# A change to a kernel

A Trainium2 kernel in Tile for eight cores. Each change is traced through the code before it is run; then its result is given, and at the end why.

## The inputs

From the reference program:

~~~python
kernel_name = 'mk_xattn_ffn_d1_seqx_r2_340537'
~~~

The reference program's inputs, by name, type and shape, before any split over the cores:

~~~text
x: bfloat16 [8, 512, 2048]
ctx_4096: bfloat16 [8, 512, 2048]
L0_ffn_W: bfloat16 [2048, 2048]
L0_ffn_bias: bfloat16 [2048]
L0_ffn_A: bfloat16 [16, 16, 2048]
L0_ffn_Bf: bfloat16 [16, 2048, 16]
L0_ffn_coeffs: bfloat16 [16]
L0_ffn_scales: bfloat16 [16]
~~~

## The kernel

This version passes the check below.

~~~python
import numpy as np
import concourse.bass as bass
import concourse.tile as tile
from concourse import mybir
from concourse.libnrt import (
    PhysicalAddress,
    get_dma_mask_from_physical,
    logical_to_physical_core_id,
)
BF = mybir.dt.bfloat16
FH = mybir.dt.float16
F32 = mybir.dt.float32
OP = mybir.AluOpType
ACT = mybir.ActivationFunctionType
ENG = mybir.EngineType
GROUPS = [list(range(8))]
P = 128
CORES = ("core_a", "core_b", "hbm")
def input_shard_spec():
    return {
        "x": (CORES, None, None),
        "ctx_4096": (CORES, None, None),
        "L0_ffn_W": (CORES, None),
        "L0_ffn_Bf": (None, CORES, None),
    }
def _bases():
    s = 1 / np.sqrt(512.0)
    ks = np.concatenate([[256], np.arange(1, 256)])[None, :]
    cyc, odd = 2 * np.pi * ks / 512, 2 * np.pi * (2 * np.arange(256)[None, :] + 1) / 1024
    j = np.arange(256)[:, None]
    h = np.where(j == 0, 0.5, 1.0)
    FC, FS, NC, NS = (s * f(w * (j - 255.5)) for w in (cyc, odd) for f in (np.cos, np.sin))
    KC, KS, KN, KM = (s * f(w * j) * h for w in (cyc, odd) for f in (np.cos, np.sin))
    FC[:, 0] = 0
    KS[:, 0] = 0
    dc = np.zeros((256, 128))
    dc[:, 0] = h[:, 0] / 1024
    last = np.zeros((128, 128))
    last[0, 0] = 0.5
    wr = np.where(ks.T == 256, 1.0, 2.0)
    t = np.arange(256)[None, :] + 0.5
    IC, IS = wr * np.cos(cyc.T * t), -wr * np.sin(cyc.T * t)
    IC[0] = 0
    HC, HS = np.cos(odd.T * t), -np.sin(odd.T * t)
    fold = lambda m: m.reshape(2, 128, -1).transpose(1, 0, 2).reshape(128, -1)
    fwd = np.concatenate([fold(m) for m in (FC, FS, KC, KS, dc)] + [last] + [fold(m) for m in (KN, KM, NC, NS)], 1)
    inv = np.concatenate([fold(m) for m in (IC, IS, IC / 2, IS / 2, HC, HS)], 1)
    eye = np.eye(128)
    eyes = np.concatenate([eye, eye, eye, -eye], 1)
    return (a.astype(np.float16) for a in (fwd, inv, eyes))
def kernel(tc, ins, outs):
    nc = tc.nc
    x, ctx = ins["x"], ins["ctx_4096"]
    W, A, Bf = ins["L0_ffn_W"], ins["L0_ffn_A"], ins["L0_ffn_Bf"]
    out = outs[0]
    fwd_np, inv_np, eyes_np = _bases()
    fwd_d = nc.inline_tensor(fwd_np, name="fwd_basis")
    inv_d = nc.inline_tensor(inv_np, name="inv_basis")
    eyes_d = nc.inline_tensor(eyes_np, name="eyes")
    NFW = fwd_np.shape[1]
    flip_d = nc.dram_tensor("flip", [256, 2048], FH)
    land = nc.dram_tensor("land", [4, 8, P * 2048], BF)
    from contextlib import ExitStack
    with ExitStack() as es:
        pool = lambda name, bufs=1, **k: es.enter_context(tc.sbuf_pool(name=name, bufs=bufs, **k))
        const = pool("const")
        keep = pool("keep")
        small = pool("small", 4)
        mid = pool("mid")
        dbl = pool("dbl", 2)
        tri = pool("tri", 3)
        quad = pool("quad", 4)
        ps = es.enter_context(tc.psum_pool(name="ps", bufs=2))
        xt = keep.tile([P, 4, 2048], BF, name="xt")
        x2 = xt[:].bitcast(FH)
        wall = keep.tile([P, 8, 16, 256], FH, name="wall")
        wmine = keep.tile([P, 16, 256], FH, name="wmine")
        fwd = const.tile([P, NFW], FH, name="fwd")
        inv = const.tile([P, 6, 2, 256], FH, name="inv")
        eyes = const.tile([P, 512], FH, name="eyes")
        vl = const.tile([P, 2048], BF, name="vl")
        eyeb = const.tile([P, P], BF, name="eyeb")
        bt = const.tile([P, 2, 256], FH, name="bt")
        eps = const.tile([P, 1], F32, name="eps")
        junk = const.tile([P, 1], F32, name="junk")
        avg = const.tile([P, P], FH, name="avg")
        mrow = const.tile([P, 256], FH, name="mrow")
        xi = const.tile([P, 2], mybir.dt.int32, name="xi")
        ki = const.tile([P, 2, 4], mybir.dt.int32, name="ki")
        ones = const.tile([1, P], FH, name="ones")
        yi = const.tile([P, 2], mybir.dt.int32, name="yi")
        mv1 = const.tile([P, 4, 2], F32, name="mv1")
        rs1 = const.tile([P, 4], F32, name="rs1")
        wa = wall[:, 0:2].rearrange("p a j o -> p (a j o)").bitcast(BF).rearrange("p (i d) -> p i d", i=4)
        jk = wall[:, 2, 0:8].rearrange("p j o -> p (j o)")
        tt, ts = nc.vector.tensor_tensor, nc.vector.tensor_scalar
        at = bass.IndirectOffsetOnAxis
        order, first_order = ExitStack(), ExitStack()
        order.enter_context(tc.manual_schedule(engines={ENG.PE, ENG.Activation, ENG.DVE}))
        first_order.enter_context(tc.manual_schedule(engines={ENG.Pool, ENG.SP}))
        nc.vector.memset(eps[:], 1e-5)
        nc.vector.memset(avg[:], -1 / 2048.0)
        nc.vector.memset(ones[:], 1.0)
        nc.scalar.activation(junk[:], eps[:], ACT.Sqrt)
        nc.gpsimd.iota(xi[:], pattern=[[-P, 2]], base=511, channel_multiplier=-1)
        for j in range(2):
            nc.sync.dma_start(out=xt[:, j, :], in_=x[0, j * P : (j + 1) * P, :])
            last_x = nc.gpsimd.indirect_dma_start(out=xt[:, 2 + j, :], out_offset=None, in_=x[0], in_offset=at(ap=xi[:, j : j + 1], axis=0))
        nc.gpsimd.iota(ki[:], pattern=[[-P * 4, 2], [1, 4]], base=1020, channel_multiplier=-4)
        nc.gpsimd.iota(yi[:], pattern=[[-P, 2]], base=255, channel_multiplier=-1)
        kts = []
        def load_ctx(c):
            kt = dbl.tile([P, 4, 512], BF, name="kt")
            first = nc.sync.dma_start(out=kt[:, 0:2, :], in_=ctx[0, 255:511, c * 512 : (c + 1) * 512].rearrange("(j p) f -> p j f", p=P))
            for j in range(2):
                nc.gpsimd.indirect_dma_start(
                    out=kt[:, 2 + j, :],
                    out_offset=None,
                    in_=ctx[0].rearrange("r (c f) -> (r c) f", c=4),
                    in_offset=at(ap=ki[:, j, c : c + 1], axis=0),
                )
            nc.sync.dma_start(out=vl[:, c * 512 : (c + 1) * 512], in_=ctx[0, 511, c * 512 : (c + 1) * 512].partition_broadcast(P))
            kts.append(kt)
            return first
        load_ctx(0)
        nc.gpsimd.dma_start(out=fwd[:, 0:2432], in_=fwd_d[:, 0:2432])
        nc.gpsimd.dma_start(out=inv[:, 0:2], in_=inv_d[:, 0:1024].rearrange("p (m t f) -> p m t f", m=2, t=2))
        tc.add_manual_dep(
            load_ctx(1).ins,
            last_x.ins.name,
            mybir.DependencyInfo(mybir.DependencyClass.Sync, mybir.DependencyReason.DATA),
            reason="x first",
        )
        nc.gpsimd.dma_start(out=fwd[:, 2432:NFW], in_=fwd_d[:, 2432:NFW])
        bfl = small.tile([P, 2, 256], BF, name="bfl", bufs=1)
        cw = small.tile([P, 2, 2], BF, name="cw", bufs=1)
        wv = small.tile([P, 2], F32, name="wv", bufs=1)
        def load_weights():
            nc.sync.dma_start(out=eyes[:], in_=eyes_d[:, :])
            nc.sync.dma_start(out=wa[:, 0:2, :], in_=W[:, :].rearrange("(h p) d -> p h d", p=P))
            for h in range(2):
                nc.sync.dma_start(
                    out=bfl[:, h, :].rearrange("p (e r) -> p e r", e=16),
                    in_=Bf[:, h * P : (h + 1) * P, :].rearrange("e o r -> o e r"),
                )
                for i, nm in enumerate(("L0_ffn_coeffs", "L0_ffn_scales")):
                    src = ins[nm][h * 8 : (h + 1) * 8].unsqueeze(1).unsqueeze(2).to_broadcast([8, 16, 1])
                    nc.sync.dma_start(out=cw[:, h, i : i + 1], in_=src)
            nc.sync.dma_start(out=wa[:, 2:4, :], in_=A[:, :, :].rearrange("e r d -> (e r) d").rearrange("(h p) d -> p h d", p=P))
            nc.sync.dma_start(out=inv[:, 2:6], in_=inv_d[:, 1024:3072].rearrange("p (m t f) -> p m t f", m=4, t=2))
        FC, FS, KC, KS, KN, KM, NC, NS = range(8)
        fb = lambda m, t, f: fwd[:, m * 512 + (m >= 4) * 384 + t * 256 + f * P :][:, 0:P]
        IC, IS, GC, GS, HC, HS = range(6)
        vl2 = vl[:].bitcast(FH)
        def dft(dst, m, src, extra=()):
            pt = ps.tile([P, 2, 512], F32, name="dftps", tag="a")
            for f in range(2):
                mms = [(fb(m, t, f), src[:, t, :]) for t in range(2)] + (list(extra) if f == 0 else [])
                for i, (a, b) in enumerate(mms):
                    nc.tensor.matmul(pt[:, f, :], lhsT=a, rhs=b, start=(i == 0), stop=(i == len(mms) - 1))
            nc.scalar.copy(dst, pt[:])
        KF, K, QF, Q, S = ([None] * 4 for _ in range(5))
        def k_fold(c, eng, parts=range(3)):
            cs = slice(c * 512, (c + 1) * 512)
            kt = kts[c]
            if 0 in parts:
                KF[c] = mid.tile([P, 2, 512], FH, name="ke"), kt[:, 0:2, :].bitcast(FH)
            ke, ko = KF[c]
            if 0 in parts:
                eng.tensor_tensor(out=ke[:], in0=kt[:, 0:2, :], in1=kt[:, 2:4, :], op=OP.add)
            if 1 in parts:
                eng.tensor_tensor(out=ko, in0=kt[:, 0:2, :], in1=kt[:, 2:4, :], op=OP.subtract)
            if 2 in parts:
                eng.tensor_tensor(out=ke[:], in0=ke[:], in1=vl2[:, cs].unsqueeze(1).to_broadcast([P, 2, 512]), op=OP.subtract)
        def k_cyc(c):
            ke, ko = KF[c]
            K[c] = kc, ks = tri.tile([P, 4, 512], FH, name="kc"), tri.tile([P, 4, 512], FH, name="ks")
            dft(kc[:, 0:2], KC, ke)
            const_part = [(fwd[:, 2048 + t * P : 2176 + t * P], ke[:, t, :]) for t in range(2)]
            const_part.append((fwd[0:1, 2304:2432], vl2[0:1, c * 512 : (c + 1) * 512]))
            dft(ks[:, 0:2], KS, ko, const_part)
        def k_odd(c):
            (ke, ko), (kc, ks) = KF[c], K[c]
            dft(kc[:, 2:4], KN, ke)
            dft(ks[:, 2:4], KM, ko)
        def q_fold(c):
            cs = slice(c * 512, (c + 1) * 512)
            xn = mid.tile([P, 4, 512], FH, name="xn")
            qe = mid.tile([P, 2, 512], FH, name="qe")
            QF[c] = qe, xn[:, 0:2, :]
            for j in range(4):
                ts(out=xn[:, j, :], in0=xt[:, j, cs], scalar1=mv1[:, j, 0:1], scalar2=rs1[:, j : j + 1], op0=OP.subtract, op1=OP.mult)
            tt(out=qe[:], in0=xn[:, 0:2, :], in1=xn[:, 2:4, :], op=OP.add)
            tt(out=xn[:, 0:2, :], in0=xn[:, 0:2, :], in1=xn[:, 2:4, :], op=OP.subtract)
        def q_dft(c):
            qe, qo = QF[c]
            Q[c] = qc, qs = mid.tile([P, 2, 512], FH, name="qc"), mid.tile([P, 2, 512], FH, name="qs")
            dft(qc[:], FC, qe)
            dft(qs[:], FS, qo)
        def cross(c):
            (qc, qs), (kc, ks) = Q[c], K[c]
            S[c] = s = mid.tile([P, 2, 2, 512], FH, name="S")
            tt(out=s[:, 0], in0=qc[:], in1=kc[:, 0:2], op=OP.mult)
            tt(out=s[:, 1], in0=qc[:], in1=ks[:, 0:2], op=OP.mult)
            tt(out=qc[:], in0=qs[:], in1=ks[:, 0:2], op=OP.mult)
            tt(out=qs[:], in0=qs[:], in1=kc[:, 0:2], op=OP.mult)
            tt(out=s[:, 0], in0=s[:, 0], in1=qc[:], op=OP.add)
            tt(out=s[:, 1], in0=s[:, 1], in1=qs[:], op=OP.subtract)
        scs = {}
        def corr(c, ct):
            cp = ps.tile([P, 2, 256], F32, name="cp", tag="corr")
            for m in range(2):
                for f in range(2):
                    nc.tensor.matmul(cp[:, m, :], lhsT=S[c][:, m, f, ct * P : (ct + 1) * P], rhs=inv[:, IC + m, f, :], start=(f == 0), stop=(f == 1))
            eo = dbl.tile([P, 2, 256], F32, name="eo")
            nc.scalar.copy(eo[:], cp[:])
            sc = quad.tile([P, 2, 257], F32, name="sc")
            scs[c, ct] = sc
            flat = sc[:].rearrange("p a b -> p (a b)")
            pool_tt = nc.gpsimd.tensor_tensor
            pool_tt(out=flat[:, 1:256], in0=eo[:, 0, 0:255], in1=eo[:, 1, 0:255], op=OP.add)
            pool_tt(out=flat[:, 257:512], in0=eo[:, 0, 1:256], in1=eo[:, 1, 1:256], op=OP.subtract)
            pool_tt(out=flat[:, 512:513], in0=eo[:, 0, 255:256], in1=eo[:, 1, 255:256], op=OP.add)
            pool_tt(out=flat[:, 0:1], in0=eo[:, 0, 0:1], in1=eo[:, 1, 0:1], op=OP.subtract)
        wns = {}
        def top(c, cts):
            ws = []
            for ct in cts:
                m8, n8 = small.tile([P, 8], F32, name="m8"), small.tile([P, 8], F32, name="n8")
                nm = small.tile([P, 2], F32, name="nm")
                ex = quad.tile([P, 2, 256], FH, name="ex")
                rest = dbl.tile([P, 2, 256], F32, name="rest")
                wns[c, ct] = ex, nm
                ws.append((scs[c, ct][:, :, 0:256], m8, n8, nm, ex, rest))
            for cp, m8, n8, nm, ex, rest in ws:
                nc.vector.max(out=m8[:], in_=cp)
            for cp, m8, n8, nm, ex, rest in ws:
                ts(out=nm[:, 0:1], in0=m8[:, 0:1], scalar1=-1.0, scalar2=None, op0=OP.mult)
                nc.scalar.activation(ex[:], cp, ACT.Exp, bias=nm[:, 0:1], scale=1.0)
            for cp, m8, n8, nm, ex, rest in ws:
                nc.vector.match_replace(out=rest[:], in_to_replace=m8[:], in_values=cp, imm_value=-3.0e38)
            for cp, m8, n8, nm, ex, rest in ws:
                nc.vector.max(out=n8[:], in_=rest[:])
            for cp, m8, n8, nm, ex, rest in ws:
                nc.vector.scalar_tensor_tensor(out=ex[:], in0=cp, scalar=n8[:, 3:4], in1=ex[:], op0=OP.is_ge, op1=OP.mult, accum_out=nm[:, 1:2])
            for cp, m8, n8, nm, ex, rest in ws:
                nc.vector.reciprocal(nm[:, 1:2], nm[:, 1:2])
        def top_scale(c, ct):
            ex, nm = wns[c, ct]
            nc.scalar.mul(ex[:], ex[:], nm[:, 1:2])
        WF = [None] * 4
        def w_fold(c, ct):
            if ct == 0:
                WF[c] = mid.tile([P, 4, 512], FH, name="wf")
            wn = wns[c, ct][0]
            wp = ps.tile([P, 4, P], F32, name="wp", tag="corr")
            for t in range(2):
                o2 = wp[:, 2 * t : 2 * t + 2, :]
                for h in range(2):
                    nc.tensor.matmul(o2, lhsT=wn[:, h, t * P : (t + 1) * P], rhs=eyes[:, h * 256 : (h + 1) * 256], start=(h == 0), stop=(h == 1))
            nc.scalar.copy(WF[c][:, :, ct * P : (ct + 1) * P], wp[:])
        WS = [None] * 4
        def w_dft(c):
            wfr = WF[c][:].rearrange("p (t e) c -> p e t c", e=2)
            WS[c] = wc, ws = mid.tile([P, 4, 512], FH, name="wc"), mid.tile([P, 4, 512], FH, name="ws")
            dft(wc[:, 0:2], FC, wfr[:, 0])
            dft(ws[:, 0:2], FS, wfr[:, 1])
            dft(wc[:, 2:4], NC, wfr[:, 0])
            dft(ws[:, 2:4], NS, wfr[:, 1])
        PR = [None] * 4
        def conv_mul(c):
            (kc, ks), (wc, ws) = K[c], WS[c]
            pr = mid.tile([P, 4, 512], FH, name="pr")
            PR[c] = pr, kc
            for h in (slice(0, 4),) if c < 2 else (slice(0, 2), slice(2, 4)):
                tt(out=pr[:, h], in0=kc[:, h], in1=wc[:, h], op=OP.mult)
                tt(out=kc[:, h], in0=kc[:, h], in1=ws[:, h], op=OP.mult)
                tt(out=wc[:, h], in0=ks[:, h], in1=wc[:, h], op=OP.mult)
                tt(out=ws[:, h], in0=ks[:, h], in1=ws[:, h], op=OP.mult)
                tt(out=kc[:, h], in0=kc[:, h], in1=wc[:, h], op=OP.subtract)
                tt(out=pr[:, h], in0=pr[:, h], in1=ws[:, h], op=OP.add)
        cvs, evs, uvs = {}, {}, {}
        def conv(c, i):
            t, o = divmod(i, 2)
            re, im = PR[c]
            cv = cvs[c, i] = ps.tile([P, 512], F32, name="cv", tag="conv")
            g, h = ((GC, re), (HS, im)) if o == 0 else ((HC, re), (GS, im))
            mms = [(inv[:, m, f, t * P : (t + 1) * P], src[:, f + (2 if m >= HC else 0), :]) for m, src in (g, h) for f in range(2)]
            if o == 0:
                mms.insert(0, (ones[:], K[c][1][0:1, 0, :]))
            for k, (a, b) in enumerate(mms):
                nc.tensor.matmul(cv[:], lhsT=a, rhs=b, start=(k == 0), stop=(k == len(mms) - 1))
        def conv_out(c, i, eng=None):
            t, o = divmod(i, 2)
            if o == 0:
                evs[c, t] = mid.tile([P, 2, 512], FH, name="ev")
            ev = evs[c, t]
            nc.scalar.copy(ev[:, o, :], cvs[c, i][:])
            if o == 1:
                eng = eng or nc.gpsimd
                uv = uvs[c, t] = mid.tile([P, 2, 512], FH, name="uv")
                eng.tensor_tensor(out=uv[:, 0, :], in0=ev[:, 0, :], in1=ev[:, 1, :], op=OP.add)
                eng.tensor_tensor(out=uv[:, 1, :], in0=ev[:, 0, :], in1=ev[:, 1, :], op=OP.subtract)
        def residual(c, t, eng):
            both = slice(t, t + 3, 2)
            cs = slice(c * 512, (c + 1) * 512)
            eng.tensor_tensor(out=x2[:, both, cs], in0=uvs[c, t][:], in1=xt[:, both, cs], op=OP.add)
        def w_small():
            tt(out=wv[:], in0=cw[:, :, 0], in1=cw[:, :, 1], op=OP.mult)
            for g in range(2):
                pt = ps.tile([P, 2, P], BF, name="pt", tag="conv")
                for h in range(2):
                    nc.tensor.transpose(pt[:, h, :], bfl[:, h, g * P : (g + 1) * P], eyeb[:])
                ts(out=bt[:, g, :].rearrange("p (h q) -> p h q", h=2), in0=pt[:], scalar1=wv[:, g : g + 1], scalar2=None, op0=OP.mult)
        def w_eff(j):
            pw = ps.tile([P, 2, 256], F32, name="pw", tag="conv")
            for k in range(2):
                ds = slice((j + k) * P, (j + k + 1) * P)
                for g in range(2):
                    nc.tensor.matmul(pw[:, k, :], lhsT=wa[:, 2 + g, ds], rhs=bt[:, g, :], start=(g == 0), stop=False)
                for h in range(2):
                    nc.tensor.matmul(pw[:, k, h * P : (h + 1) * P], lhsT=wa[:, h, ds], rhs=eyes[:, 0:P], start=False, stop=(h == 1))
            nc.scalar.copy(wmine[:, j : j + 2, :], pw[:])
        def w_centre():
            pm = ps.tile([P, 256], F32, name="pm", tag="conv")
            for j in range(16):
                nc.tensor.matmul(pm[:], lhsT=avg[:], rhs=wmine[:, j, :], start=(j == 0), stop=(j == 15))
            nc.scalar.copy(mrow[:], pm[:])
            for j in range(0, 16, 4):
                tt(out=wmine[:, j : j + 4, :], in0=wmine[:, j : j + 4, :], in1=mrow[:].unsqueeze(1).to_broadcast([P, 4, 256]), op=OP.add)
        gathers = ExitStack()
        def w_gather():
            cc = gathers.enter_context(tc.collective(replica_groups=GROUPS, shared_outs=[wall[:]], sems=1))
            inc = cc.remote_dma_broadcast_einops(
                wall[:].rearrange("p r j o -> p r (j o)"),
                wmine[:].rearrange("p j o -> p (j o)"),
                remote_sem=cc.sems[0],
                repeat="R p f -> S p R f",
            )
            return lambda: cc.wait_inc(cc.sems[0], inc, acquire=[wall[:]])
        double_last = lambda c: nc.scalar.mul(vl2[:, c * 512 : (c + 1) * 512], vl[:, c * 512 : (c + 1) * 512], 2.0)
        double_last(0)
        sm = small.tile([P, 2], F32, name="sm")
        nc.scalar.activation(jk, xt[:, 2, :], ACT.Square, accum_out=sm[:, 1:2])
        nc.scalar.activation(jk, xt[:, 2, :], ACT.Identity, accum_out=sm[:, 0:1])
        load_weights()
        for j in (0, 1, 3):
            st = small.tile([P, 4, 6], F32, name="st")
            for c in range(4):
                nc.vector.bn_stats(out=st[:, c, :], in_=xt[:, j, c * 512 : (c + 1) * 512])
            nc.vector.bn_aggr(out=mv1[:, j, :], in_=st[:])
        ts(out=sm[:], in0=sm[:], scalar1=1 / 2048.0, scalar2=None, op0=OP.mult)
        nc.vector.tensor_copy(mv1[:, 2, 0:1], sm[:, 0:1])
        tt(out=mv1[:, 2, 1:2], in0=sm[:, 0:1], in1=sm[:, 0:1], op=OP.mult)
        tt(out=mv1[:, 2, 1:2], in0=sm[:, 1:2], in1=mv1[:, 2, 1:2], op=OP.subtract)
        nc.scalar.activation(rs1[:], mv1[:, :, 1], ACT.Sqrt, bias=eps[:], scale=1.0)
        nc.scalar.activation(junk[:], rs1[:, 0:1], ACT.Exp, scale=0.0)
        k_fold(0, nc.vector)
        nc.vector.reciprocal(rs1[:], rs1[:])
        q_fold(0)
        warm = ps.tile([P, 512], F32, name="warm", tag="conv")
        for i in range(32):
            nc.tensor.matmul(warm[:], lhsT=avg[:], rhs=xt[:, i // 12, (i % 4) * 512 : (i % 4 + 1) * 512], start=True, stop=True)
        k_cyc(0)
        q_dft(0)
        double_last(1)
        q_fold(1)
        k_odd(0)
        k_fold(1, nc.vector)
        cross(0)
        k_cyc(1)
        nc.vector.tensor_copy(eyeb[:], eyes[:, 0:P])
        corr(0, 0)
        corr(0, 1)
        load_ctx(2)
        for c in range(4):
            corr(c, 2)
            corr(c, 3)
            if c < 2:
                double_last(c + 2)
                k_fold(c + 2, nc.gpsimd, [0])
            top(c, (0, 1))
            for i in range(2):
                if c > 0:
                    conv(c - 1, i)
                elif i == 0:
                    k_odd(1)
                    load_ctx(3)
                else:
                    q_dft(1)
                    w_small()
            for i in range(2):
                top_scale(c, i)
            if c > 0:
                for i in range(2):
                    conv_out(c - 1, i)
            if c < 2:
                k_fold(c + 2, nc.gpsimd, [1, 2])
            if c == 1:
                w_centre()
                gathered = w_gather()
            top(c, (2, 3))
            for i in range(2):
                w_fold(c, i)
            for i in range(2, 4):
                if c > 0:
                    conv(c - 1, i)
                else:
                    w_eff(4 * i - 8)
                    w_eff(4 * i - 6)
            for i in range(2, 4):
                top_scale(c, i)
            for i in range(2, 4):
                w_fold(c, i)
            if c > 0:
                residual(c - 1, 0, nc.gpsimd)
                for i in range(2, 4):
                    conv_out(c - 1, i)
            if c == 3:
                nc.scalar.activation(junk[:], wns[3, 3][1][:, 1:2], ACT.Sqrt)
            w_dft(c)
            if c < 3:
                cross(c + 1)
            if c < 2:
                q_fold(c + 2)
                k_cyc(c + 2)
            conv_mul(c)
            if c < 3:
                corr(c + 1, 0)
                corr(c + 1, 1)
            if c > 0:
                residual(c - 1, 1, nc.gpsimd)
            if c == 0:
                w_eff(8)
                w_eff(10)
            if c < 2:
                k_odd(c + 2)
                q_dft(c + 2)
            if c == 0:
                w_eff(12)
                w_eff(14)
        first_order.close()
        gathered()
        gathers.close()
        bias = vl
        nc.sync.dma_start(out=bias[:], in_=ins["L0_ffn_bias"][:].partition_broadcast(P))
        xT = lambda l: wmine[:, (l % 2) * 8 : (l % 2) * 8 + 8, :].rearrange("p a (b q) -> p (a b) q", b=2)
        def transp(l, j0, n):
            tp = ps.tile([P, n, P], FH, name="tp", tag="corr")
            for j in range(n):
                nc.tensor.transpose(tp[:, j, :], x2[:, l, (j0 + j) * P : (j0 + j + 1) * P], eyes[:, 0:P])
            nc.scalar.copy(xT(l)[:, j0 : j0 + n, :], tp[:])
        def ffn(fp, l, o0, js, n=1024):
            w = min(n, 512)
            for o in range(0, n, 512):
                r = (o0 + o) // 256
                for j in js:
                    nc.tensor.matmul(
                        fp[:, o // 512, 0:w].rearrange("p (r o) -> p r o", o=256),
                        lhsT=xT(l)[:, j, :],
                        rhs=wall[:, r : r + w // 256, j, :],
                        start=(j == 0),
                        stop=(j == 15),
                    )
        def rstd2(l):
            mv = small.tile([P, 4], F32, name="mv2")
            st = small.tile([P, 4, 6], F32, name="st")
            for c in range(4):
                nc.vector.bn_stats(out=st[:, c, :], in_=x2[:, l, c * 512 : (c + 1) * 512])
            nc.vector.bn_aggr(out=mv[:, 0:2], in_=st[:])
            nc.scalar.activation(mv[:, 3:4], mv[:, 1:2], ACT.Sqrt, bias=eps[:], scale=1.0)
            nc.vector.reciprocal(mv[:, 3:4], mv[:, 3:4])
            return mv
        def add_bias(l):
            tt(out=x2[:, l, :], in0=x2[:, l, :], in1=bias[:], op=OP.add)
        n_ob = [0]
        def finish_cols(cc, fp, mv, l, o0, n, sem):
            ob = mid.tile([P, 2048], BF, name="ob", tag=("wc", "ws")[n_ob[0] % 2])
            n_ob[0] += 1
            os_ = slice(o0, o0 + n)
            nc.vector.scalar_tensor_tensor(out=ob[:, 0:n], in0=fp.rearrange("p a b -> p (a b)")[:, 0:n], scalar=mv[:, 3:4], in1=x2[:, l, os_], op0=OP.mult, op1=OP.add)
            ls = slice(l * P, (l + 1) * P)
            ld = land[l, :, o0 * P : (o0 + n) * P].rearrange("r (p o) -> r p o", p=P)
            for arm in tc.SwitchCoreId([ENG.Pool, ENG.SP], n=128):
                r = arm.logical % 8
                base = arm.logical - r
                phys = lambda q: logical_to_physical_core_id(base + q, arm.node_id_4, trn_type="TRN2")
                if r == 0:
                    if l == 0 and o0 == 0:
                        cc.wait_entry_barrier(synchronizes=[land[:]])
                    tot = sum(bin(get_dma_mask_from_physical(phys(q), arm.pa.phys)).count("1") for q in range(1, 8))
                    nc.sync.dma_start(out=out[0, ls, os_], in_=ob[:, 0:n])
                    cc.wait_inc(sem, tot, acquire=[ld])
                    for q in range(1, 8):
                        nc.sync.dma_start(out=out[q, ls, os_], in_=ld[q])
                else:
                    dp = PhysicalAddress.from_phys(phys(0), node_id=arm.node_id_4)
                    cc.remote_dma(
                        ld[r],
                        ob[:, 0:n],
                        remote_sem=sem,
                        pid=dp.pnc,
                        routing_id=dp.rid,
                        dma_engine_mask=get_dma_mask_from_physical(arm.pa.phys, dp.phys),
                    )
        with tc.collective(replica_groups=GROUPS, shared_outs=[land[:]], sems=10) as cc:
            fps = [ps.tile([P, 2, 512], F32, name="fp", tag="a") for _ in range(2)]
            transp(0, 0, 8)
            transp(0, 8, 4)
            ffn(fps[0], 0, 0, range(12))
            transp(1, 0, 8)
            transp(1, 8, 4)
            ffn(fps[1], 0, 1024, range(12))
            conv(3, 0)
            conv_out(3, 0)
            conv(3, 1)
            conv_out(3, 1, nc.vector)
            residual(3, 0, nc.vector)
            conv(3, 2)
            conv_out(3, 2)
            transp(0, 12, 4)
            conv(3, 3)
            conv_out(3, 3, nc.vector)
            residual(3, 1, nc.vector)
            mv = rstd2(0)
            add_bias(0)
            nc.sync.dma_start(out=flip_d[:, :].rearrange("(t p) d -> p t d", p=P), in_=x2[:, 2:4, :])
            for j in range(2):
                nc.gpsimd.indirect_dma_start(out=x2[:, 2 + j, :], out_offset=None, in_=flip_d[:, :], in_offset=at(ap=yi[:, j : j + 1], axis=0))
            ffn(fps[0], 0, 0, range(12, 16))
            transp(1, 12, 4)
            finish_cols(cc, fps[0][:], mv, 0, 0, 1024, cc.sems[0])
            ffn(fps[1], 0, 1024, range(12, 16))
            finish_cols(cc, fps[1][:], mv, 0, 1024, 1024, cc.sems[1])
            n_sem = 2
            for l in range(1, 4):
                mv = rstd2(l)
                add_bias(l)
                o0 = 0
                for n in (1024, 1024) if l < 3 else (1024, 512, 256, 256):
                    if o0 == 1024 and l < 3:
                        transp(l + 1, 0, 8)
                        transp(l + 1, 8, 8)
                    fp = ps.tile([P, 2, 512], F32, name="fp", tag="a")
                    ffn(fp, l, o0, range(16), n)
                    finish_cols(cc, fp[:], mv, l, o0, n, cc.sems[n_sem])
                    n_sem += 1
                    o0 += n
        order.close()
~~~

## The check

Each version is built for the chip and then run in the instruction-level simulator with its race detector on. The run must end, and the outputs must be finite and agree with the reference within bounds. A version can fail by a data race, a semaphore race, a deadlock, NaN or inf, wrong values, a read of memory that it has not written, or a refusal by the build. The simulator fills memory that was never written with NaN and refuses most reads of bytes that still belong to an earlier tile. Tile gives a tile its slot at its first write; tiles of one tag take their slots in the order in which the code first writes them, while other ready work may be reordered; a deadlock over slots is found when the kernel is built. The race detector takes semaphore waits and drains, with what follows from them, as order. Queue order serves between TensorE's matmuls and transposes, except in the row-tile case below; on another engine it does not order a compute instruction's write after an earlier compute instruction's read, whatever the distance. It also counts as data races, when nothing orders them, two engines on one PSUM bank and 32-partition quadrant, reads included; two matmuls from different row tiles of one tiling mode into one bank and quadrant; and two Pool instructions in which different Q7 cores both read or both write the same 16 partitions, the cores being counted from each operand's start partition. A wait on an engine's compute instruction covers its earlier compute instructions. Most reads of SBUF or PSUM bytes last written under another tensor's name are refused, padding included.

## Change 1, to the kernel above

~~~diff
--- before.py
+++ after.py
@@ -59,17 +59,16 @@
     eyes_d = nc.inline_tensor(eyes_np, name="eyes")
     NFW = fwd_np.shape[1]
     flip_d = nc.dram_tensor("flip", [256, 2048], FH)
-    land = nc.dram_tensor("land", [4, 8, P * 2048], BF)
+    land = nc.dram_tensor("land", [3, 7, P * 1024], BF)
     from contextlib import ExitStack
     with ExitStack() as es:
         pool = lambda name, bufs=1, **k: es.enter_context(tc.sbuf_pool(name=name, bufs=bufs, **k))
         const = pool("const")
         keep = pool("keep")
         small = pool("small", 4)
-        mid = pool("mid")
-        dbl = pool("dbl", 2)
-        tri = pool("tri", 3)
-        quad = pool("quad", 4)
+        mids = ExitStack()
+        mpool = lambda name, bufs: mids.enter_context(tc.sbuf_pool(name=name, bufs=bufs))
+        mid, dbl, tri, quad = mpool("mid", 1), mpool("dbl", 2), mpool("tri", 3), mpool("quad", 4)
         ps = es.enter_context(tc.psum_pool(name="ps", bufs=2))
         xt = keep.tile([P, 4, 2048], BF, name="xt")
         x2 = xt[:].bitcast(FH)
@@ -84,7 +83,6 @@
         eps = const.tile([P, 1], F32, name="eps")
         junk = const.tile([P, 1], F32, name="junk")
         avg = const.tile([P, P], FH, name="avg")
-        mrow = const.tile([P, 256], FH, name="mrow")
         xi = const.tile([P, 2], mybir.dt.int32, name="xi")
         ki = const.tile([P, 2, 4], mybir.dt.int32, name="ki")
         ones = const.tile([1, P], FH, name="ones")
@@ -92,6 +90,7 @@
         mv1 = const.tile([P, 4, 2], F32, name="mv1")
         rs1 = const.tile([P, 4], F32, name="rs1")
         wa = wall[:, 0:2].rearrange("p a j o -> p (a j o)").bitcast(BF).rearrange("p (i d) -> p i d", i=4)
+        mrow = wall[:, 3, 0, :]
         jk = wall[:, 2, 0:8].rearrange("p j o -> p (j o)")
         tt, ts = nc.vector.tensor_tensor, nc.vector.tensor_scalar
         at = bass.IndirectOffsetOnAxis
@@ -132,7 +131,7 @@
             reason="x first",
         )
         nc.gpsimd.dma_start(out=fwd[:, 2432:NFW], in_=fwd_d[:, 2432:NFW])
-        bfl = small.tile([P, 2, 256], BF, name="bfl", bufs=1)
+        bfl = wall[:, 3, 2:4, :].bitcast(BF)
         cw = small.tile([P, 2, 2], BF, name="cw", bufs=1)
         wv = small.tile([P, 2], F32, name="wv", bufs=1)
         def load_weights():
@@ -152,19 +151,26 @@
         fb = lambda m, t, f: fwd[:, m * 512 + (m >= 4) * 384 + t * 256 + f * P :][:, 0:P]
         IC, IS, GC, GS, HC, HS = range(6)
         vl2 = vl[:].bitcast(FH)
-        def dft(dst, m, src, extra=()):
-            pt = ps.tile([P, 2, 512], F32, name="dftps", tag="a")
+        def dft(dst, m, src, extra=(), tag="a"):
+            if tag == "a":
+                pt = ps.tile([P, 2, 512], F32, name="dftps", tag="a")
+                out = [pt[:, 0, :], pt[:, 1, :]]
+            else:
+                out = [ps.tile([P, 512], F32, name="dftps1", tag=tag)[:] for _ in range(2)]
             for f in range(2):
                 mms = [(fb(m, t, f), src[:, t, :]) for t in range(2)] + (list(extra) if f == 0 else [])
                 for i, (a, b) in enumerate(mms):
-                    nc.tensor.matmul(pt[:, f, :], lhsT=a, rhs=b, start=(i == 0), stop=(i == len(mms) - 1))
-            nc.scalar.copy(dst, pt[:])
+                    nc.tensor.matmul(out[f], lhsT=a, rhs=b, start=(i == 0), stop=(i == len(mms) - 1))
+                if tag != "a":
+                    nc.scalar.copy(dst[:, f, :], out[f])
+            if tag == "a":
+                nc.scalar.copy(dst, pt[:])
         KF, K, QF, Q, S = ([None] * 4 for _ in range(5))
         def k_fold(c, eng, parts=range(3)):
             cs = slice(c * 512, (c + 1) * 512)
             kt = kts[c]
             if 0 in parts:
-                KF[c] = mid.tile([P, 2, 512], FH, name="ke"), kt[:, 0:2, :].bitcast(FH)
+                KF[c] = dbl.tile([P, 2, 512], FH, name="ke"), kt[:, 0:2, :].bitcast(FH)
             ke, ko = KF[c]
             if 0 in parts:
                 eng.tensor_tensor(out=ke[:], in0=kt[:, 0:2, :], in1=kt[:, 2:4, :], op=OP.add)
@@ -185,8 +191,8 @@
             dft(ks[:, 2:4], KM, ko)
         def q_fold(c):
             cs = slice(c * 512, (c + 1) * 512)
-            xn = mid.tile([P, 4, 512], FH, name="xn")
-            qe = mid.tile([P, 2, 512], FH, name="qe")
+            xn = dbl.tile([P, 4, 512], FH, name="xn")
+            qe = dbl.tile([P, 2, 512], FH, name="qe")
             QF[c] = qe, xn[:, 0:2, :]
             for j in range(4):
                 ts(out=xn[:, j, :], in0=xt[:, j, cs], scalar1=mv1[:, j, 0:1], scalar2=rs1[:, j : j + 1], op0=OP.subtract, op1=OP.mult)
@@ -263,10 +269,11 @@
         def w_dft(c):
             wfr = WF[c][:].rearrange("p (t e) c -> p e t c", e=2)
             WS[c] = wc, ws = mid.tile([P, 4, 512], FH, name="wc"), mid.tile([P, 4, 512], FH, name="ws")
+            other = "a" if c < 3 else "conv"
             dft(wc[:, 0:2], FC, wfr[:, 0])
-            dft(ws[:, 0:2], FS, wfr[:, 1])
+            dft(ws[:, 0:2], FS, wfr[:, 1], tag=other)
             dft(wc[:, 2:4], NC, wfr[:, 0])
-            dft(ws[:, 2:4], NS, wfr[:, 1])
+            dft(ws[:, 2:4], NS, wfr[:, 1], tag=other)
         PR = [None] * 4
         def conv_mul(c):
             (kc, ks), (wc, ws) = K[c], WS[c]
@@ -325,9 +332,10 @@
             pm = ps.tile([P, 256], F32, name="pm", tag="conv")
             for j in range(16):
                 nc.tensor.matmul(pm[:], lhsT=avg[:], rhs=wmine[:, j, :], start=(j == 0), stop=(j == 15))
-            nc.scalar.copy(mrow[:], pm[:])
+            nc.scalar.copy(mrow, pm[:])
             for j in range(0, 16, 4):
-                tt(out=wmine[:, j : j + 4, :], in0=wmine[:, j : j + 4, :], in1=mrow[:].unsqueeze(1).to_broadcast([P, 4, 256]), op=OP.add)
+                eng = nc.gpsimd if j == 12 else nc.vector
+                eng.tensor_tensor(out=wmine[:, j : j + 4, :], in0=wmine[:, j : j + 4, :], in1=mrow.unsqueeze(1).to_broadcast([P, 4, 256]), op=OP.add)
         gathers = ExitStack()
         def w_gather():
             cc = gathers.enter_context(tc.collective(replica_groups=GROUPS, shared_outs=[wall[:]], sems=1))
@@ -338,6 +346,24 @@
                 repeat="R p f -> S p R f",
             )
             return lambda: cc.wait_inc(cc.sems[0], inc, acquire=[wall[:]])
+        xT = lambda l: wmine[:, (l % 2) * 8 : (l % 2) * 8 + 8, :].rearrange("p a (b q) -> p (a b) q", b=2)
+        def transp(l, j0, n):
+            tp = ps.tile([P, n, P], FH, name="tp", tag="corr")
+            for j in range(n):
+                nc.tensor.transpose(tp[:, j, :], x2[:, l, (j0 + j) * P : (j0 + j + 1) * P], eyes[:, 0:P])
+            nc.scalar.copy(xT(l)[:, j0 : j0 + n, :], tp[:])
+        def ffn(fp, l, o0, js, n=1024):
+            w = min(n, 512)
+            for o in range(0, n, 512):
+                r = (o0 + o) // 256
+                for j in js:
+                    nc.tensor.matmul(
+                        fp[:, o // 512, 0:w].rearrange("p (r o) -> p r o", o=256),
+                        lhsT=xT(l)[:, j, :],
+                        rhs=wall[:, r : r + w // 256, j, :],
+                        start=(j == 0),
+                        stop=(j == 15),
+                    )
         double_last = lambda c: nc.scalar.mul(vl2[:, c * 512 : (c + 1) * 512], vl[:, c * 512 : (c + 1) * 512], 2.0)
         double_last(0)
         sm = small.tile([P, 2], F32, name="sm")
@@ -364,21 +390,24 @@
         k_cyc(0)
         q_dft(0)
         double_last(1)
+        k_fold(1, nc.vector)
         q_fold(1)
+        cross(0)
         k_odd(0)
-        k_fold(1, nc.vector)
-        cross(0)
         k_cyc(1)
         nc.vector.tensor_copy(eyeb[:], eyes[:, 0:P])
-        corr(0, 0)
-        corr(0, 1)
+        for i in range(4):
+            corr(0, i)
         load_ctx(2)
         for c in range(4):
-            corr(c, 2)
-            corr(c, 3)
             if c < 2:
                 double_last(c + 2)
                 k_fold(c + 2, nc.gpsimd, [0])
+            if c == 3:
+                gathered()
+                gathers.close()
+                fps = [ps.tile([P, 2, 512], F32, name="fp", tag="a")]
+                transp(0, 0, 8)
             top(c, (0, 1))
             for i in range(2):
                 if c > 0:
@@ -394,20 +423,21 @@
             if c > 0:
                 for i in range(2):
                     conv_out(c - 1, i)
+            if 0 < c < 3:
+                q_dft(c + 1)
+            if c == 3:
+                ffn(fps[0], 0, 0, range(8))
             if c < 2:
                 k_fold(c + 2, nc.gpsimd, [1, 2])
-            if c == 1:
-                w_centre()
-                gathered = w_gather()
             top(c, (2, 3))
             for i in range(2):
                 w_fold(c, i)
             for i in range(2, 4):
                 if c > 0:
                     conv(c - 1, i)
-                else:
-                    w_eff(4 * i - 8)
-                    w_eff(4 * i - 6)
+                if c < 2:
+                    w_eff(8 * c + 4 * i - 8)
+                    w_eff(8 * c + 4 * i - 6)
             for i in range(2, 4):
                 top_scale(c, i)
             for i in range(2, 4):
@@ -423,45 +453,25 @@
                 cross(c + 1)
             if c < 2:
                 q_fold(c + 2)
+            if c < 3:
+                corr(c + 1, 0)
+                corr(c + 1, 1)
+            if c == 1:
+                w_centre()
+                gathered = w_gather()
+            if c < 2:
                 k_cyc(c + 2)
             conv_mul(c)
             if c < 3:
-                corr(c + 1, 0)
-                corr(c + 1, 1)
+                corr(c + 1, 2)
+                corr(c + 1, 3)
             if c > 0:
                 residual(c - 1, 1, nc.gpsimd)
-            if c == 0:
-                w_eff(8)
-                w_eff(10)
             if c < 2:
                 k_odd(c + 2)
-                q_dft(c + 2)
-            if c == 0:
-                w_eff(12)
-                w_eff(14)
         first_order.close()
-        gathered()
-        gathers.close()
         bias = vl
         nc.sync.dma_start(out=bias[:], in_=ins["L0_ffn_bias"][:].partition_broadcast(P))
-        xT = lambda l: wmine[:, (l % 2) * 8 : (l % 2) * 8 + 8, :].rearrange("p a (b q) -> p (a b) q", b=2)
-        def transp(l, j0, n):
-            tp = ps.tile([P, n, P], FH, name="tp", tag="corr")
-            for j in range(n):
-                nc.tensor.transpose(tp[:, j, :], x2[:, l, (j0 + j) * P : (j0 + j + 1) * P], eyes[:, 0:P])
-            nc.scalar.copy(xT(l)[:, j0 : j0 + n, :], tp[:])
-        def ffn(fp, l, o0, js, n=1024):
-            w = min(n, 512)
-            for o in range(0, n, 512):
-                r = (o0 + o) // 256
-                for j in js:
-                    nc.tensor.matmul(
-                        fp[:, o // 512, 0:w].rearrange("p (r o) -> p r o", o=256),
-                        lhsT=xT(l)[:, j, :],
-                        rhs=wall[:, r : r + w // 256, j, :],
-                        start=(j == 0),
-                        stop=(j == 15),
-                    )
         def rstd2(l):
             mv = small.tile([P, 4], F32, name="mv2")
             st = small.tile([P, 4, 6], F32, name="st")
@@ -473,77 +483,79 @@
             return mv
         def add_bias(l):
             tt(out=x2[:, l, :], in0=x2[:, l, :], in1=bias[:], op=OP.add)
-        n_ob = [0]
-        def finish_cols(cc, fp, mv, l, o0, n, sem):
-            ob = mid.tile([P, 2048], BF, name="ob", tag=("wc", "ws")[n_ob[0] % 2])
-            n_ob[0] += 1
+        transp(0, 8, 4)
+        ffn(fps[0], 0, 0, range(8, 12))
+        transp(1, 0, 8)
+        transp(1, 8, 4)
+        fps.append(ps.tile([P, 2, 512], F32, name="fp", tag="a"))
+        ffn(fps[1], 0, 1024, range(12))
+        conv(3, 0)
+        conv_out(3, 0)
+        conv(3, 1)
+        conv_out(3, 1, nc.vector)
+        residual(3, 0, nc.vector)
+        conv(3, 2)
+        conv_out(3, 2)
+        transp(0, 12, 4)
+        conv(3, 3)
+        conv_out(3, 3, nc.vector)
+        residual(3, 1, nc.vector)
+        nc.sync.dma_start(out=flip_d[:, :].rearrange("(t p) d -> p t d", p=P), in_=x2[:, 2:4, :])
+        for j in range(2):
+            nc.gpsimd.indirect_dma_start(out=x2[:, 2 + j, :], out_offset=None, in_=flip_d[:, :], in_offset=at(ap=yi[:, j : j + 1], axis=0))
+        mids.close()
+        fin = pool("fin", 1, reuse_waits="tile")
+        pieces = [(l, o0, 1024) for l in range(3) for o0 in (0, 1024)] + [(3, 0, 1024), (3, 1024, 512), (3, 1536, 256), (3, 1792, 256)]
+        lands = []
+        for k, (l, o0, n) in enumerate(pieces):
+            if k < 3:
+                lands.append(land[k].rearrange("r (p o) -> p r o", p=P))
+            else:
+                lands.append(fin.tile([P, 7, n], BF, name=f"land{k}")[:])
+        def finish_cols(cc, k, fp, mv):
+            l, o0, n = pieces[k]
+            ob = fin.tile([P, 1024], BF, name="ob", bufs=4)
             os_ = slice(o0, o0 + n)
             nc.vector.scalar_tensor_tensor(out=ob[:, 0:n], in0=fp.rearrange("p a b -> p (a b)")[:, 0:n], scalar=mv[:, 3:4], in1=x2[:, l, os_], op0=OP.mult, op1=OP.add)
             ls = slice(l * P, (l + 1) * P)
-            ld = land[l, :, o0 * P : (o0 + n) * P].rearrange("r (p o) -> r p o", p=P)
+            ld = lands[k]
             for arm in tc.SwitchCoreId([ENG.Pool, ENG.SP], n=128):
                 r = arm.logical % 8
                 base = arm.logical - r
                 phys = lambda q: logical_to_physical_core_id(base + q, arm.node_id_4, trn_type="TRN2")
                 if r == 0:
-                    if l == 0 and o0 == 0:
-                        cc.wait_entry_barrier(synchronizes=[land[:]])
+                    if k == 0:
+                        cc.wait_entry_barrier(synchronizes=[land[:]] + lands[3:])
                     tot = sum(bin(get_dma_mask_from_physical(phys(q), arm.pa.phys)).count("1") for q in range(1, 8))
                     nc.sync.dma_start(out=out[0, ls, os_], in_=ob[:, 0:n])
-                    cc.wait_inc(sem, tot, acquire=[ld])
-                    for q in range(1, 8):
-                        nc.sync.dma_start(out=out[q, ls, os_], in_=ld[q])
+                    cc.wait_inc(cc.sems[k], tot, acquire=[ld])
+                    nc.sync.dma_start(out=out[1:8, ls, os_].rearrange("r p o -> p r o"), in_=ld)
                 else:
                     dp = PhysicalAddress.from_phys(phys(0), node_id=arm.node_id_4)
                     cc.remote_dma(
-                        ld[r],
+                        ld[:, r - 1, :],
                         ob[:, 0:n],
-                        remote_sem=sem,
+                        remote_sem=cc.sems[k],
                         pid=dp.pnc,
                         routing_id=dp.rid,
                         dma_engine_mask=get_dma_mask_from_physical(arm.pa.phys, dp.phys),
                     )
-        with tc.collective(replica_groups=GROUPS, shared_outs=[land[:]], sems=10) as cc:
-            fps = [ps.tile([P, 2, 512], F32, name="fp", tag="a") for _ in range(2)]
-            transp(0, 0, 8)
-            transp(0, 8, 4)
-            ffn(fps[0], 0, 0, range(12))
-            transp(1, 0, 8)
-            transp(1, 8, 4)
-            ffn(fps[1], 0, 1024, range(12))
-            conv(3, 0)
-            conv_out(3, 0)
-            conv(3, 1)
-            conv_out(3, 1, nc.vector)
-            residual(3, 0, nc.vector)
-            conv(3, 2)
-            conv_out(3, 2)
-            transp(0, 12, 4)
-            conv(3, 3)
-            conv_out(3, 3, nc.vector)
-            residual(3, 1, nc.vector)
-            mv = rstd2(0)
-            add_bias(0)
-            nc.sync.dma_start(out=flip_d[:, :].rearrange("(t p) d -> p t d", p=P), in_=x2[:, 2:4, :])
-            for j in range(2):
-                nc.gpsimd.indirect_dma_start(out=x2[:, 2 + j, :], out_offset=None, in_=flip_d[:, :], in_offset=at(ap=yi[:, j : j + 1], axis=0))
-            ffn(fps[0], 0, 0, range(12, 16))
-            transp(1, 12, 4)
-            finish_cols(cc, fps[0][:], mv, 0, 0, 1024, cc.sems[0])
-            ffn(fps[1], 0, 1024, range(12, 16))
-            finish_cols(cc, fps[1][:], mv, 0, 1024, 1024, cc.sems[1])
-            n_sem = 2
-            for l in range(1, 4):
-                mv = rstd2(l)
-                add_bias(l)
-                o0 = 0
-                for n in (1024, 1024) if l < 3 else (1024, 512, 256, 256):
-                    if o0 == 1024 and l < 3:
-                        transp(l + 1, 0, 8)
-                        transp(l + 1, 8, 8)
+        with tc.collective(replica_groups=GROUPS, shared_outs=[land[:]] + lands[3:], sems=len(pieces)) as cc:
+            mv = None
+            for k, (l, o0, n) in enumerate(pieces):
+                if o0 == 0:
+                    mv = rstd2(l)
+                    add_bias(l)
+                if l == 0:
+                    fp = fps[k]
+                    ffn(fp, l, o0, range(12, 16))
+                else:
                     fp = ps.tile([P, 2, 512], F32, name="fp", tag="a")
                     ffn(fp, l, o0, range(16), n)
-                    finish_cols(cc, fp[:], mv, l, o0, n, cc.sems[n_sem])
-                    n_sem += 1
-                    o0 += n
+                if k == 0:
+                    transp(1, 12, 4)
+                elif o0 == 0 and l < 3:
+                    transp(l + 1, 0, 8)
+                    transp(l + 1, 8, 8)
+                finish_cols(cc, k, fp[:], mv)
         order.close()
~~~

### Trace

1. The hunks, in order.
   - `land` shrinks to `[3, 7, P * 1024]`. The mid, dbl, tri and quad pools move onto `mids`.
   - `mrow` becomes `wall[:, 3, 0, :]`, and `bfl` becomes `wall[:, 3, 2:4, :]`.
   - `dft` gains a `tag` that can use two one-bank PSUM tiles.
   - `ke`, `xn` and `qe` move to `dbl`. `w_dft(3)` sends half its work to tag `conv`.
   - `w_centre` gives its last quarter to Pool. `transp` and `ffn` move up.
   - Before the loop: `k_fold(1)`, `q_fold(1)`, `cross(0)`, `k_odd(0)`, then four `corr`.
   - In the loop: `gathered()` and the first `ffn` at c = 3, `q_dft(c + 1)` at c = 1 and 2, `w_eff(8..14)` beside `conv(0, 2..3)` at c = 1, `w_centre` and `w_gather` later, and `corr` split in two pairs.
   - Tail: `mids.close()`, a pool `fin`, SBUF landing tiles, ten pieces and ten semaphores.

2. SBUF space, in bytes with 32-byte padding.
   - keep is 16384 + 65536 + 8192 = 90112. const is 22240. small is about 1088.
   - mid is 28672 (qc, qs, S, wf, wc, ws, pr, ev, uv). dbl is 32768 (kt, eo, rest, ke, xn, qe, twice each). tri is 24576. quad is 4 × 2080 + 4096 = 12416.
   - The sum is 211872. The Trainium skill's SBUF page leaves about 208 KiB = 212992 after the DMA scratch, so it fits by about 1.1 KB.
   - `fin` takes 8192 + 4 × 14336 + 7168 + 2 × 3584 = 79872, inside the 98432 that `mids` frees.

3. `mrow` and `bfl` inside `wall`. `bfl` occupies rows 2 and 3 of block 3, `mrow` row 0 and `jk` is in block 2, so they are disjoint. `bfl` is written by DMA before `w_small` reads it. `mrow` is written by `nc.scalar.copy(mrow, pm[:])` before the four adds, and the gather into `wall` is issued after them in `w_gather`, declared with `shared_outs=[wall[:]]`. Names and order hold.

4. The moved `q_dft`. `cross(2)` at c = 1 needs Q[2], now made earlier in that trip, and K[2], made by `k_cyc(2)` at c = 0. `cross(3)` at c = 2 likewise has Q[3] from that trip and K[3] from c = 1. The third `xn` needs the slot of the first, whose reader `q_dft(0)` is already issued. The third `ke` needs `k_odd(0)`, also issued. Closed.

5. `corr` and its slots. `sc` has 4 buffers. `corr(0, 0..3)` fills all four. `corr(1, 0)` comes after `top(0, ...)` has read `sc` of (0, 0), and `corr(1, 2)` after that of (0, 2). `S` is rewritten by `cross(1)` only after all four `corr(0, i)` are issued. No wait points forward.

6. Tag `a` at c = 3. `fps[0]` takes one two-bank slot at `ffn(fps[0], 0, 0, range(8))`. The two tag-`a` calls of `w_dft(3)` then use the other slot in turn, each copied out before the next. `fps[1]` takes that slot afterwards. Tag `a` has at most two live tiles.

7. Tag `conv`: do the moved `w_eff` calls find slots? The PSUM pool is `bufs=2`, and `cv`, `pw`, `pm`, `pt` and `warm` all carry `tag="conv"` with no override.
   - The printed loop is `for i in range(2, 4): if c > 0: conv(c - 1, i)`, then `if c < 2: w_eff(8 * c + 4 * i - 8); w_eff(8 * c + 4 * i - 6)`.
   - c = 0: no `conv`. The calls are `w_eff(0)`, `(2)`, `(4)`, `(6)`, each copied out by `nc.scalar.copy(wmine[:, j : j + 2, :], pw[:])` at once. Two slots suffice.
   - c = 1, i = 2: `conv(0, 2)` takes slot A. `w_eff(8)` takes B and frees it with its copy. `w_eff(10)` takes B again and frees it.
   - c = 1, i = 3: `conv(0, 3)` takes B. Now `w_eff(12)` wants a slot, while A holds cv(0, 2) and B holds cv(0, 3).

8. Who frees A or B? The only reader of these tiles is `nc.scalar.copy(ev[:, o, :], cvs[c, i][:])` in `conv_out`. For (0, 2) and (0, 3) that is in `for i in range(2, 4): conv_out(c - 1, i)`, printed after `top_scale`, `w_fold` and `residual`. It therefore follows `w_eff(12)` and `w_eff(14)` in code order.

9. Could that ACT copy run ahead? `order.enter_context(tc.manual_schedule(engines={ENG.PE, ENG.Activation, ENG.DVE}))` is open until `order.close()` at the very end, so PE and ACT keep code order.
   - On ACT, the `wmine` copy of `w_eff(12)` comes before `conv_out(0, 2)` and needs the matmuls of `w_eff(12)`.
   - On PE, those matmuls need a `conv` slot, which only `conv_out(0, 2)` or `(0, 3)` frees.
   - The cycle is: PE `w_eff(12)` → slot → ACT `conv_out` → ACT copy of `w_eff(12)` → PE `w_eff(12)`. If slots were given in strict rotation, `w_eff(10)` would already meet it.

10. Did the earlier placement have this? There `w_eff(8..14)` ran at the end of c = 0, with no live `cv`, and `w_centre` at c = 1 followed `conv_out(0, 0..1)`. At most two `conv` tiles were live at once, so the new third one comes from this change.

11. The remaining places. In `w_dft(3)`, tag `conv` is clear, as `conv_out(2, 2..3)` precedes it. `gathered()` at c = 3 follows every core's own send at c = 1. `transp(0, 0, 8)` reads columns finished by `residual(0, 0)` and `residual(1, 0)`. In the tail, `ld[:, r - 1, :]` covers 0..6 for r = 1..7, and the store writes `out[1:8]`. Nothing there comes earlier than step 9.

12. Weighing: three live tiles on a two-slot PSUM tag, with the releasing read behind the third tile's own copy in ACT's fixed order, is certain on every schedule and is met when the slots are assigned. The forecast is a deadlock over slots found when the kernel is built.

Verdict before the run: it deadlocks (chance of passing: 4 in 100).

### Result

The version deadlocked.

~~~text
concourse.bass_interp.DeadlockException: Deadlock detected!
Tile pw_821 (needed by I-822, InstMatmult from kernel.py::327) is waiting for a slot of tag 'conv' of pool 'ps' (bufs=2); all of that tag's slots are held by cv_790, cv_816.
If the tiles on a line above must be live at the same time, raise bufs= for their tag or give some of them another tag.
Core 0, ins I-823, InstMatmult from kernel.py::327 deadlocked waiting for instruction I-822, InstMatmult from kernel.py::327 to start in instruction I-823
Core 0, ins I-824, InstMatmult from kernel.py::329 deadlocked waiting for instruction I-823, InstMatmult from kernel.py::327 to start in instruction I-824
Core 0, ins I-825, InstMatmult from kernel.py::329 deadlocked waiting for instruction I-824, InstMatmult from kernel.py::329 to start in instruction I-825
Core 0, ins I-825, InstMatmult from kernel.py::329 deadlocked waiting for instruction I-823, InstMatmult from kernel.py::327 to start in instruction I-825
Core 0, ins I-826, InstMatmult from kernel.py::327 deadlocked waiting for instruction I-825, InstMatmult from kernel.py::329 to start in instruction I-826
Core 0, ins I-826, InstMatmult from kernel.py::327 deadlocked waiting for instruction I-824, InstMatmult from kernel.py::329 to start in instruction I-826
Core 0, ins I-826, InstMatmult from kernel.py::327 deadlocked waiting for instruction I-823, InstMatmult from kernel.py::327 to start in instruction I-826
Core 0, ins I-827, InstMatmult from kernel.py::327 deadlocked waiting for instruction I-826, InstMatmult from kernels/tile_own_5
~~~

## Trying a fix

Steps 7 to 9 found it: cv_790 is `conv(0, 2)`, cv_816 `conv(0, 3)`, and pw_821 the tile of `w_eff(12)`, both slots of `conv` being held. Each trip must finish its `w_eff` pair before its `conv`, while one slot is still free.

~~~diff
--- before.py
+++ after.py
@@ -434,9 +434,9 @@
                 w_fold(c, i)
             for i in range(2, 4):
-                if c > 0:
-                    conv(c - 1, i)
                 if c < 2:
                     w_eff(8 * c + 4 * i - 8)
                     w_eff(8 * c + 4 * i - 6)
+                if c > 0:
+                    conv(c - 1, i)
             for i in range(2, 4):
                 top_scale(c, i)
~~~

At c = 1, `w_eff(8)` and `w_eff(10)` run with no live `cv`, `w_eff(12)` and `w_eff(14)` with only that of `conv(0, 2)`; `conv(0, 3)` then takes the second slot. Live tiles peak at two, no space is added, and `w_centre` still follows all of `wmine`. The remaining risk is a fault in the tail that the first one hid, such as the SBUF landing tiles in `fin` or the early close of `gathers`. A pass is more likely than not. Chance of passing: 73 in 100.

The patched version passed the check.

The run confirms that the reordered lines remove the slot cycle and that no other fault stops the simulated run; the patched version was not run on a chip. "Each trip must finish its `w_eff` pair" asks too much: `w_eff(8)` and `w_eff(10)` got slots behind `conv(0, 2)`. The patch cures the fault and keeps `w_eff(8)` to `w_eff(14)` and `conv(0, 2..3)` in the same loop at c = 1. It gives up `conv` ahead of its `w_eff` pair in PE order.

## Why change 1 failed

A tile of a pool's tag can be written once one of that tag's `bufs` slots is free, and a slot is freed by its tile's last access, here its last reader. Where `tc.manual_schedule` fixes PE and Activation order, that reader must not stand behind work that needs the slot. The rule comes in part from the check's text and the message. Before the change, `w_eff(8)` to `w_eff(14)` ran at the end of c = 0, with no live `cv`.

On a chip. The build stops while the instructions are being ordered, so no program exists and nothing reaches a chip.

The trace in hindsight. Steps 7 to 9 decided it, and they hold. The message also settles step 9's conditional remark on "strict rotation": the blocked tile comes after `cv_816`, so `w_eff(10)` got its slot and a freed slot is reused. The space sum of step 2 recounts to 211872 bytes, and the patched version, with the same pools, shows that it fits. The pass also supports steps 3 to 6 and 11, whose lines outside the reordered ones the patch leaves as they were.

To carry over. When work that allocates from a pool's tag is moved between allocations of that tag whose last readers come later, count the live tiles against `bufs` at each call, and check whether the fixed engine order puts the freeing reader behind the blocked work.
